# A change to a kernel

A Trainium2 kernel in raw Bass. Each change is traced through the code before it is run; then its result is given, and at the end why.

## The inputs

The reference program's inputs, by name, type and shape:

~~~text
x: float32 [16, 256, 320]
ctx_2048: float32 [16, 256, 512]
fside_S_0: float32 [256]
L0_xattn_Wq: float32 [320, 320]
L0_xattn_Wk: float32 [512, 320]
L0_xattn_Wv: float32 [512, 320]
L0_xattn_Wk_ip: float32 [512, 320]
L0_xattn_Wv_ip: float32 [512, 320]
L0_xattn_Wout: float32 [320, 320]
L0_xattn_bout: float32 [320]
L1_xattn_W_q: float32 [320, 320]
L1_xattn_W_k: float32 [512, 320]
L1_xattn_W_v: float32 [512, 320]
L1_xattn_W_k_ip: float32 [512, 320]
L1_xattn_W_v_ip: float32 [512, 320]
L1_xattn_W_out: float32 [320, 320]
L1_xattn_b_out: float32 [320]
~~~

## The kernel

This version passes the check below.

~~~python
from contextlib import ExitStack
import concourse.bass as bass
from concourse import mybir
F32 = mybir.dt.float32
F32R = mybir.dt.float32r
BF16 = mybir.dt.bfloat16
ALU = mybir.AluOpType
ACT = mybir.ActivationFunctionType
AX = mybir.AxisListType
B, S, C, CD, H, D = 16, 256, 320, 512, 20, 16
T = 256
HG = 4
SLOT = 32
CC = [(0, 107), (107, 107), (214, 106)]
MT = [(0, 128), (128, 128), (256, 64)]
KC = CD // 128
Q_PARTS = (0, 0, 0, 1, 1, 2)
K_PARTS = (0, 1, 2, 0, 1, 0)
KQ = 16 * len(Q_PARTS)
NATK = KQ
TRK = KQ + 4
LEAD = 11
SCALE = float(D) ** -0.5
EPS = 1e-12
class Plan:
    ENGINES = ("sync", "gpsimd", "scalar", "vector", "tensor")
    def __init__(self, per):
        self.ops = {e: [] for e in self.ENGINES}
        self.count, self.at, self.seen = {}, {}, {e: {} for e in self.ENGINES}
        self.period, self.per = -1, per
        self.starts = {}
    def start(self, period):
        self.period = period
        self.starts[period] = dict(self.count)
    def op(self, eng, fn, need=(), done=None, step=1):
        waits = []
        for label in need:
            if label is None:
                continue
            if label not in self.at:
                idx = label[1][0] if isinstance(label[1], tuple) else label[1]
                assert idx < 0, label
                continue
            kind, value = self.at[label]
            if self.seen[eng].get(kind, 0) < value:
                self.seen[eng][kind] = value
                waits.append((kind, value))
        if done is not None:
            kind, idx = done
            self.count[kind] = self.count.get(kind, 0) + step
            self.at[done] = (kind, self.count[kind])
            self.at[(kind.rstrip("01"), idx)] = (kind, self.count[kind])
            done = kind
        self.ops[eng].append((self.period, tuple(waits), fn, done, step))
    def same(self, p, q, grow):
        for e in self.ENGINES:
            a = [o for o in self.ops[e] if o[0] == p]
            b = [o for o in self.ops[e] if o[0] == q]
            if len(a) != len(b):
                return False
            for x, y in zip(a, b):
                if x[3] != y[3] or [w[0] for w in x[1]] != [w[0] for w in y[1]]:
                    return False
                if any(v + (q - p) * grow.get(k, 0) != w for (k, v), (_, w) in zip(x[1], y[1])):
                    return False
        return True
    def emit(self, nc, ctx):
        last = max(self.starts)
        first = None
        for f in range(1, last):
            grow = {k: self.starts[f + 1].get(k, 0) - self.starts[f].get(k, 0) for k in self.count}
            ends = [p for p in range(f + 1, last) if all(self.same(f, q, grow) for q in range(f + 1, p + 1))]
            if ends:
                first, end = f, ends[-1]
                break
        assert first is not None and end - first >= 4, (first, last)
        sems = {k: ctx.enter_context(nc.semaphore("s_" + k)) for k in self.count}
        block = ctx.enter_context(nc.Block())
        def run(eng, period, i):
            for p, waits, fn, done, step in self.ops[eng[0]]:
                if p != period:
                    continue
                for k, v in waits:
                    eng[1].wait_ge(sems[k], v if i is None else v + i * grow[k])
                ins = fn(eng[1], (lambda b: b) if i is None else (lambda b: b + i * self.per))
                if done is not None:
                    ins.then_inc(sems[done], step)
        def program(name, e):
            for p in range(-1, first):
                run((name, e), p, None)
            if any(o[0] == first for o in self.ops[name]):
                with e.Fori(0, end - first + 1) as i:
                    run((name, e), first, i)
            for p in range(end + 1, last + 2):
                run((name, e), p, None)
        @block.sync
        def _(e):
            program("sync", e)
            for k, v in self.count.items():
                if k.startswith("store"):
                    e.wait_ge(sems[k], v)
        @block.gpsimd
        def _(e):
            program("gpsimd", e)
        @block.scalar
        def _(e):
            program("scalar", e)
        @block.vector
        def _(e):
            program("vector", e)
        @block.tensor
        def _(e):
            program("tensor", e)
def xattn_layer(nc, ctx, first_layer, x_nat, x_t, ctx_t, mask, wq, wk, wv, wki, wvi, wout, bias,
                ident_h, sel_h, kmask_h, vmask_h, parts_h, y_nat, y_t):
    NT = 77 if first_layer else T - 4
    NI = T - NT
    L0 = first_layer
    def sb(name, shape, dt=F32):
        return ctx.enter_context(nc.sbuf_tensor(name + ("_0" if L0 else "_1"), shape, dt))
    def bank(name):
        return ctx.enter_context(nc.psum_tensor(name + ("_0" if L0 else "_1"), [128, 512], F32))
    WQ = sb("WQ", [128, 3, C])
    WO = sb("WO", [128, 3, C])
    WK, WKI, WV, WVI = (sb(n, [128, KC, C]) for n in ("WK", "WKI", "WV", "WVI"))
    BIAS = sb("BIAS", [128, C])
    IDENT = sb("IDENT", [128, 128])
    MASK = sb("MASK", [128, 2])
    XT = sb("XT", [128, 2, 3, S])
    CT = sb("CT", [128, 2, KC, T])
    XN = sb("XN", [128, 2, 2, C])
    QKF = sb("QKF", [128, 3, 2 * S])
    RES = sb("RES", [128, 2 * S])
    PARTS = sb("PARTS", [128, 3, 3, 2 * S], BF16)
    QS = sb("QS", [TRK, 2, H, S], BF16)
    KS = sb("KS", [TRK, 2, H, T], BF16)
    MX = sb("MX", [128, 2, 2, 8])
    NH = sb("NH", [8, 2, 2, S], BF16)
    NP = 8
    P = sb("P", [128, NP, 2 * S])
    PVS = sb("PVS", [128, 2 * S])
    ON = sb("ON", [128, 2, 2 if L0 else 1, 2, H * SLOT])
    HS = sb("HS", [128, 2, C])
    HT = sb("HT", [128, 3, S])
    Y = sb("Y", [128, 2, C])
    XB = sb("XB", [128, 2, C])
    R1 = sb("R1", [128, 2, 2, H])
    VB = sb("VB", [128, 2, 2, H, SLOT])
    if L0:
        VA = sb("VA", [NT, 2, H, SLOT])
        CZ = sb("CZ", [128, KC, 128])
        IPONE = sb("IPONE", [128, H])
        G0 = sb("G0", [NT, T])
        TPM = sb("TPM", [128, 4, 2])
        TP = sb("TP", [128, 2, NT])
        TPN = sb("TPN", [128, 2, NT])
        TPT = sb("TPT", [NT, S])
        SN = sb("SN", [128, 2, 2, NI])
        ST = sb("ST", [128, 2, 2 * S])
        TMP = sb("TMP", [128, 2, 2, NI])
        TA = sb("TA", [128, 2, 2 * S])
        YT = sb("YT", [128, 3, S])
    else:
        GH = sb("GH", [128, 2, 4, 128], F32R)
        GL = sb("GL", [128, 2, 3, 128], F32R)
        NS = 4
        PH = sb("PH", [128, NS, 2 * S], F32R)
        PM = sb("PM", [128, NS, 2 * S])
        E21 = sb("E21", [128, SLOT])
        ONES = sb("ONES", [128, 128])
        ZP = sb("ZP", [128, 2, 2 * S])
        ZS = sb("ZS", [128, NP, S])
        SQ = sb("SQ", [128, KC, 4])
        CIP = sb("CIP", [128, KC, 80])
        RN = sb("RN", [128, 3, 4])
        RNI = sb("RNI", [128, 2, 4])
        KMASK = sb("KMASK", [128, 8, 4])
        KBD = sb("KBD", [128, 3, 8, 4])
        VMASK = sb("VMASK", [80, C])
        VIP = sb("VIP", [80, 2, C])
        SC = sb("SC", [128, 2, 2, 80])
        HALF = sb("HALF", [128, 2, H])
        NRM = sb("NRM", [128, 4, 2, H])
        FU = sb("FU", [128, 6, 2, 80])
        FM = sb("FM", [128, 4, 2, H])
        PT = sb("PT", [80, S])
    NAT = [bank(f"NAT{k}") for k in range(2)]
    TR = [bank(f"TR{k}") for k in range(2)]
    PV = bank("PV")
    n_misc = 3 if L0 else 2
    MISC = [bank(f"MISC{k}") for k in range(n_misc)]
    if not L0:
        GP = bank("GP")
    pl = Plan(2)
    op = pl.op
    qk_bank = {}
    misc_state = {"n": 0, "last": [None] * n_misc}
    def misc():
        k = misc_state["n"] % n_misc
        misc_state["n"] += 1
        return k, misc_state["last"][k]
    def free_after(k, label):
        misc_state["last"][k] = label
    def setup():
        n_w = 0
        def load(dst, src):
            op("sync", lambda e, bx: e.dma_start(dst, src), done=("w", 0), step=16)
        for c, (c0, cn) in enumerate(CC):
            load(WQ[0:cn, c, :], wq[c0:c0 + cn, :])
            load(WO[0:cn, c, :], wout[c0:c0 + cn, :])
        for w_sb, w_dr in ((WK, wk), (WKI, wki), (WV, wv), (WVI, wvi)):
            load(w_sb[:, :, :], w_dr.rearrange("(k p) n -> p k n", p=128))
        load(BIAS[:, :], bias)
        load(IDENT[:, :], ident_h)
        load(MASK[:, :], mask)
        for par in range(2):
            load(KS[KQ:TRK, par, :, :], sel_h)
        if not L0:
            load(KMASK[:, :, :], kmask_h)
            load(VMASK[:, :], vmask_h)
        ms = lambda ap, v: op("vector", lambda e, bx: e.memset(ap, v), done=("init", 0))
        ms(QS[KQ:TRK, :, :, :], 0.0)
        ms(VB[:, :, :, :, :], 0.0)
        if L0:
            ms(VA[:, :, :, :], 0.0)
            op("vector", lambda e, bx: e.memset(VA[:, :, :, D:D + 1], 1.0), need=[("init", 0)], done=("init", 0))
            ms(G0[:, :], 0.0)
            ms(CZ[:, :, :], 0.0)
            load(IPONE[:, :], vmask_h)
            op("vector", lambda e, bx: e.tensor_copy(VB[:, :, 0, :, D], IPONE[:, :].unsqueeze(1).broadcast_to([128, 2, H])),
               need=[("w", 0), ("init", 0)], done=("init", 0))
            op("vector", lambda e, bx: e.memset(VB[:, :, 1, :, D:D + 1], 1.0), need=[("init", 0)], done=("init", 0))
        else:
            ms(KS[0:KQ, :, :, NT:T], 0.0)
            ms(GH[:, :, :, :].bitcast(F32), 0.0)
            ms(GL[:, :, :, :].bitcast(F32), 0.0)
            ms(E21[:, :], 0.0)
            ms(ONES[:, :], 1.0)
            ms(HALF[:, :, :], 0.5)
            ms(KBD[:, :, :, :], 0.0)
            op("vector", lambda e, bx: e.memset(E21[:, 21:22], 1.0), need=[("init", 0)], done=("init", 0))
            op("vector", lambda e, bx: e.memset(VB[:, :, 0, :, D:D + 1], 1.0), done=("init", 0))
            op("vector", lambda e, bx: e.memset(VB[0:NT - 128, :, 1, :, D:D + 1], 1.0), done=("init", 0))
        op("tensor", lambda e, bx: e.transpose(MISC[0][:, 0:128], IDENT[:, :], IDENT[:, :]),
           need=[("w", 0), ("init", 0)], done=("warm", 0))
    READY = [("w", 0), ("init", 0)]
    def loads(b):
        p = b % 2
        for c, (c0, cn) in enumerate(CC):
            op("sync", lambda e, bx, c=c, c0=c0, cn=cn: e.dma_start(XT[0:cn, p, c, :], x_t[bx(b), c0:c0 + cn, :]),
               need=[("qk", (b - 2, 2))], done=(f"ld{p}", b), step=16)
        op("sync", lambda e, bx: e.dma_start(CT[:, p, :, :], ctx_t[bx(b)].rearrange("(k q) t -> q k t", q=128)),
           need=[("ctlast", b - 2), ("ctpool", b - 2)], done=(f"ld{p}", b), step=16)
    def load_residual(b):
        p = b % 2
        op("sync", lambda e, bx: e.dma_start(XN[:, p, :, :], x_nat[bx(b)].rearrange("(a q) c -> q a c", q=128)),
           need=[("xb", b - 2)], done=(f"xn{p}", b), step=16)
    def group(out, pairs, need, done=None):
        for n, (lhs, rhs) in enumerate(pairs):
            op("tensor", lambda e, bx, n=n, lhs=lhs, rhs=rhs: e.matmul(
                out, lhs, rhs, start=(n == 0), stop=(n == len(pairs) - 1)),
               need=need if n == 0 else (), done=done if n == len(pairs) - 1 else None)
    def project_q(b, m):
        p, (m0, mn) = b % 2, MT[m]
        qk_bank[m], last = misc()
        group(MISC[qk_bank[m]][0:mn, 0:S], [(WQ[0:cn, c, m0:m0 + mn], XT[0:cn, p, c, :]) for c, (_, cn) in enumerate(CC)],
              READY + [("ld", b), last])
        free_after(qk_bank[m], ("qkh", (b, m)))
    def project_k(b, m):
        p, (m0, mn), k = b % 2, MT[m], qk_bank[m]
        group(MISC[k][0:mn, S:S + NT], [(WK[:, c, m0:m0 + mn], CT[:, p, c, 0:NT]) for c in range(KC)], ())
        group(MISC[k][0:mn, S + NT:S + T], [(WKI[:, c, m0:m0 + mn], CT[:, p, c, NT:T]) for c in range(KC)], (),
              ("qk", (b, m)))
        op("scalar", lambda e, bx: e.copy(QKF[0:mn, m, :], MISC[k][0:mn, :]),
           need=[("qk", (b, m)), ("parts", (b - 1, m)), ("qkfread", b - 1)], done=("qkf", (b, m)))
        op("scalar", lambda e, bx: e.copy(PARTS[0:mn, m, 0, :], MISC[k][0:mn, :]),
           need=[("spill", b - 1)], done=("qkh", (b, m)))
        op("gpsimd", lambda e, bx: e.tensor_tensor(RES[0:mn, :], QKF[0:mn, m, :], PARTS[0:mn, m, 0, :], ALU.subtract),
           need=[("qkh", (b, m)), ("parts", (b, m - 1) if m else (b - 1, 2))], done=("split", (b, m)))
    def split_rest(b, m):
        mn = MT[m][1]
        op("scalar", lambda e, bx: e.copy(PARTS[0:mn, m, 1, :], RES[0:mn, :]), need=[("split", (b, m))], done=("split2", (b, m)))
        op("gpsimd", lambda e, bx: e.tensor_tensor(PARTS[0:mn, m, 2, :], RES[0:mn, :], PARTS[0:mn, m, 1, :], ALU.subtract),
           need=[("split2", (b, m))], done=("parts", (b, m)))
    def spill_parts(b):
        p = b % 2
        for m, (m0, mn) in enumerate(MT):
            for qk in range(2):
                op("sync", lambda e, bx, m=m, m0=m0, mn=mn, qk=qk: e.dma_start(
                    parts_h[p, qk, :, m0:m0 + mn, :].rearrange("j r t -> r j t"),
                    PARTS[0:mn, m, :, qk * S:(qk + 1) * S]),
                   need=[("parts", (b, m)), ("stack", b - 2)], done=("spill", b), step=16)
    def stack_parts(b):
        p = b % 2
        for r in range(len(Q_PARTS)):
            for qk, dst, parts, n in ((0, QS, Q_PARTS, S), (1, KS, K_PARTS, T if L0 else NT)):
                op("sync", lambda e, bx, r=r, qk=qk, dst=dst, parts=parts, n=n: e.dma_start(
                    dst[16 * r:16 * r + 16, p, :, 0:n],
                    parts_h[p, qk, parts[r], :, 0:n].rearrange("(h d) t -> d h t", d=D)),
                   need=[("spill", b), ("trans", 20 * (b - 2) + 19)] + READY, done=(f"stack{p}", b), step=16)
    def project_v(b, which):
        p = b % 2
        k, last = misc()
        tag = ("vmm", (b, which))
        need = READY + [("ld", b), last] + ([("cz", b)] if L0 else [])
        if L0:
            lhs, w, n, dst = {
                0: (lambda c: CT[:, p, c, 0:NT], WV, NT, VA[:, p, :, 0:D]),
                1: (lambda c: CZ[:, c, :], WVI, 128, VB[:, p, 0, :, 0:D]),
                2: (lambda c: CT[:, p, c, 128:T], WVI, 128, VB[:, p, 1, :, 0:D]),
            }[which]
        else:
            lhs, w, n, dst = {
                0: (lambda c: CT[:, p, c, 0:128], WV, 128, VB[:, p, 0, :, 0:D]),
                1: (lambda c: CT[:, p, c, 128:NT], WV, NT - 128, VB[0:NT - 128, p, 1, :, 0:D]),
            }[which]
        group(MISC[k][0:n, 0:C], [(lhs(c), w[:, c, :]) for c in range(KC)], need, tag)
        src = MISC[k][0:n, 0:C].rearrange("p (h d) -> p h d", d=D)
        op("scalar", lambda e, bx: e.copy(dst, src), need=[tag, ("pv", (b - 2, 4))] + READY, done=("v", b))
        pl.at[("vs", (b, which))] = pl.at[("v", b)]
        free_after(k, ("vs", (b, which)))
        if which == (2 if L0 else 1):
            pl.at[("ctlast", b)] = pl.at[tag]
    def clear_text(b):
        op("gpsimd", lambda e, bx: e.tensor_copy(CZ[:, :, NT:128], CT[:, b % 2, :, NT:128]),
           need=READY + [("ld", b), ("ctlast", b - 1)], done=("cz", b))
        pl.at[("ctpool", b)] = pl.at[("cz", b)]
    def text_logits(b):
        k, last = misc()
        for a in range(2):
            group(MISC[k][:, a * NT:(a + 1) * NT],
                  [(QKF[0:mn, m, a * 128:(a + 1) * 128], QKF[0:mn, m, S:S + NT]) for m, (_, mn) in enumerate(MT)],
                  [("qkf", (b, 2)), last], ("tl", b))
        pl.at[("qkfread", b)] = pl.at[("tl", b)]
        lg = MISC[k][:, 0:2 * NT].rearrange("p (a t) -> p a t", a=2)
        op("vector", lambda e, bx: e.tensor_reduce(TPM[:, 0, :], lg, AX.X, ALU.max, negate=True),
           need=[("tl", b), ("tpn", b - 1)], done=("tmax", b))
        op("vector", lambda e, bx: e.tensor_scalar(TPM[:, 1, :], TPM[:, 0, :], SCALE, None, ALU.mult),
           need=[("tmax", b), ("texp", b - 1)], done=("tbias", b))
        for a in range(2):
            op("scalar", lambda e, bx, a=a: e.activation(TP[:, a, :], MISC[k][:, a * NT:(a + 1) * NT], ACT.Exp,
                                                         bias=TPM[:, 1, a:a + 1], scale=SCALE,
                                                         accum_out=TPM[:, 2, a:a + 1]),
               need=[("tbias", b), ("tpn", b - 1)], done=("texp", b))
        free_after(k, ("texp", b))
        op("vector", lambda e, bx: e.reciprocal(TPM[:, 3, :], TPM[:, 2, :]), need=[("texp", b), ("tpn", b - 1)], done=("trz", b))
        op("vector", lambda e, bx: e.tensor_tensor(TPN[:, :, :], TP[:, :, :],
                                                   TPM[:, 3, :].unsqueeze(2).broadcast_to([128, 2, NT]), ALU.mult),
           need=[("trz", b), ("tpt", b - 1)], done=("tpn", b))
    def gram_text_ip(b):
        k, last = misc()
        group(MISC[k][0:NT, 0:NI], [(CT[:, b % 2, c, 0:NT], CT[:, b % 2, c, NT:T]) for c in range(KC)],
              READY + [("ld", b), last], ("g0", b))
        op("scalar", lambda e, bx: e.mul(G0[:, NT:T], MISC[k][0:NT, 0:NI], 0.5),
           need=[("g0", b), ("stmm", b - 1)] + READY, done=("g0s", b))
        free_after(k, ("g0s", b))
    def probs_t(b):
        k, last = misc()
        for a in range(2):
            op("tensor", lambda e, bx, a=a: e.transpose(MISC[k][0:NT, a * 128:(a + 1) * 128], TPN[:, a, :], IDENT[:, :]),
               need=[("tpn", b), last], done=("tpt", b))
        op("scalar", lambda e, bx: e.copy(TPT[:, :], MISC[k][0:NT, 0:S]), need=[("tpt", b), ("stmm", b - 1)], done=("tpts", b))
        free_after(k, ("tpts", b))
    def sem_natural(b):
        k, last = misc()
        for a in range(2):
            group(MISC[k][:, a * NI:(a + 1) * NI], [(TPT[:, a * 128:(a + 1) * 128], G0[:, NT:T])],
                  [("tpts", b), ("g0s", b), last], ("snmm", b))
        op("scalar", lambda e, bx: e.copy(SN[:, b % 2, :, :], MISC[k][:, 0:2 * NI].rearrange("p (a t) -> p a t", a=2)),
           need=[("snmm", b), ("max", 20 * (b - 2) + 19)], done=("sn", b))
        free_after(k, ("sn", b))
    def sem_transposed(b):
        k, last = misc()
        for a in range(2):
            group(MISC[k][:, a * S:(a + 1) * S], [(G0[:, a * 128:(a + 1) * 128], TPT[:, :])], [last], ("stmm", b))
        op("scalar", lambda e, bx: e.copy(ST[:, b % 2, :], MISC[k][:, :]),
           need=[("stmm", b), ("sadd", 20 * (b - 2) + 19)], done=("st", b))
        free_after(k, ("st", b))
    def gram(b, which):
        p = b % 2
        k, last = misc()
        need = READY + [("ld", b), last]
        if which == 0:
            group(MISC[k][:, 0:128], [(CT[:, p, c, 0:128], CT[:, p, c, 0:128]) for c in range(KC)], need)
            group(MISC[k][:, 128:132], [(CT[:, p, c, 0:128], CT[:, p, c, NT:T]) for c in range(KC)], (), ("gr", (b, 0)))
            jobs = [(0, slice(0, 128), MISC[k][:, 0:128])]
            n, c0, tt = 128, 128, 0
        else:
            n, c0, tt = NT - 128, NT, 1
            group(MISC[k][0:n, 0:T], [(CT[:, p, c, 128:NT], CT[:, p, c, :]) for c in range(KC)], need, ("gr", (b, 1)))
            jobs = [(1, slice(0, 128), MISC[k][0:n, 0:128]), (2, slice(0, n), MISC[k][0:n, 128:NT])]
        op("scalar", lambda e, bx: e.copy(VB[0:n, p, tt, :, D + 1:D + 5],
                                          MISC[k][0:n, c0:c0 + 4].unsqueeze(1).broadcast_to([n, H, 4])),
           need=[("gr", (b, which)), ("pv", (b - 2, 4))] + READY, done=("vc", b))
        for blk, cols, src in jobs:
            op("scalar", lambda e, bx, blk=blk, cols=cols, src=src: e.copy(GH[0:n, p, blk, cols], src),
               need=[("gpmm", 20 * (b - 2) + 19)], done=("gh", b))
        for blk, cols, src in jobs:
            op("vector", lambda e, bx, blk=blk, cols=cols, src=src: e.tensor_tensor(
                GL[0:n, p, blk, cols], src, GH[0:n, p, blk, cols].bitcast(F32), ALU.subtract),
               need=[("gh", b), ("gpmm", 20 * (b - 2) + 19)], done=("gl", b))
        pl.at[("gl", (b, which))] = pl.at[("gl", b)]
        free_after(k, ("gl", (b, which)))
    def gram_mirror(b):
        p, n = b % 2, NT - 128
        k, last = misc()
        op("tensor", lambda e, bx: e.transpose(MISC[k][:, 0:n], GH[0:n, p, 1, :].bitcast(F32), IDENT[0:n, 0:n]),
           need=[("gh", b), last], done=("g12", b))
        op("scalar", lambda e, bx: e.copy(GH[:, p, 3, 0:n], MISC[k][:, 0:n]),
           need=[("g12", b), ("gpmm", 20 * (b - 2) + 19)], done=("g12s", b))
        op("vector", lambda e, bx: e.tensor_scalar(GL[0:n, p, 1, :], GL[0:n, p, 1, :].bitcast(F32), 2.0, None, ALU.mult),
           need=[("gl", b)], done=("gl2", b))
        free_after(k, ("g12s", b))
    def ip_copies(b):
        p = b % 2
        ipc = CT[:, p, :, NT:T]
        op("gpsimd", lambda e, bx: e.tensor_tensor(SQ[:, :, :], ipc, ipc, ALU.mult),
           need=READY + [("ld", b), ("rnmm", b - 1)], done=("cip", b))
        op("gpsimd", lambda e, bx: e.tensor_copy(CIP[:, :, :].rearrange("p k (h n) -> p k h n", n=4),
                                                 ipc.unsqueeze(2).broadcast_to([128, KC, H, 4])),
           need=[("vipmm", b - 1)], done=("cip", b))
        pl.at[("ctpool", b)] = pl.at[("cip", b)]
    def ip_values(b):
        k, last = misc()
        group(MISC[k][0:80, 0:C], [(CIP[:, c, :], WVI[:, c, :]) for c in range(KC)], [("cip", b), last], ("vipmm", b))
        op("vector", lambda e, bx: e.tensor_tensor(VIP[:, b % 2, :], MISC[k][0:80, 0:C], VMASK[:, :], ALU.mult),
           need=READY + [("vipmm", b), ("ipmm", (b - 2, 1))], done=("vip", b))
        free_after(k, ("vip", b))
    def ip_norms(b):
        k, last = misc()
        group(MISC[k][:, 0:4], [(ONES[:, :], SQ[:, c, :]) for c in range(KC)], [("cip", b), last], ("rnmm", b))
        op("vector", lambda e, bx: e.tensor_copy(RN[:, 0, :], MISC[k][:, 0:4]), need=[("rnmm", b), ("rn", (b - 1, 1))], done=("rn", (b, 0)))
        free_after(k, ("rn", (b, 0)))
        op("gpsimd", lambda e, bx: e.tensor_tensor(RN[:, 1, :], RN[:, 0, :], HALF[:, 0, 0:4], ALU.pow),
           need=READY + [("rn", (b, 0)), ("rn", (b - 1, 2))], done=("rn1", b))
    def invert_ip_norms(b):
        op("vector", lambda e, bx: e.tensor_scalar(RN[:, 2, :], RN[:, 1, :], EPS, None, ALU.max),
           need=[("rn1", b), ("rn", (b - 1, 2))], done=("rn", (b, 1)))
        op("vector", lambda e, bx: e.reciprocal(RNI[:, b % 2, :], RN[:, 2, :]), need=[("rn", (b, 1)), ("fu", (b - 2, 0))], done=("rn", (b, 2)))
    def ip_keys(b):
        op("vector", lambda e, bx: e.tensor_tensor(
            KBD[:, 0:2, :, :], KMASK[:, :, :].unsqueeze(1).broadcast_to([128, 2, 8, 4]),
            QKF[:, 0:2, S + NT:S + T].unsqueeze(2).broadcast_to([128, 2, 8, 4]), ALU.mult),
           need=READY + [("qkf", (b, 2)), ("scmm", b - 1)], done=("kbd", b))
        op("vector", lambda e, bx: e.tensor_tensor(
            KBD[0:64, 2, :, :], KMASK[0:64, :, :], QKF[0:64, 2, S + NT:S + T].unsqueeze(1).broadcast_to([64, 8, 4]),
            ALU.mult), done=("kbd", b))
    def ip_scores(b):
        k, last = misc()
        for a in range(2):
            for m, (_, mn) in enumerate(MT):
                w = mn // 4
                group(MISC[k][:, a * 80 + m * 32:a * 80 + m * 32 + w],
                      [(QKF[0:mn, m, a * 128:(a + 1) * 128], KBD[0:mn, m, 0:w // 4, :])],
                      [("kbd", b), last], ("scmm", b))
        pl.at[("qkfread", b)] = pl.at[("scmm", b)]
        op("vector", lambda e, bx: e.tensor_scalar(SC[:, b % 2, :, :], MISC[k][:, 0:160].rearrange("p (a n) -> p a n", a=2),
                                                   SCALE, None, ALU.mult),
           need=[("scmm", b), ("fu", (b - 2, 1))], done=("sc", b))
        free_after(k, ("sc", b))
    def maxima(s):
        b, h = divmod(s, H)
        p, k, gp, j = b % 2, s % 2, (s // HG) % 2, h % HG
        for a in range(2):
            op("tensor", lambda e, bx, a=a: e.matmul(
                NAT[k][:, a * T:(a + 1) * T], QS[0:NATK, p, h, a * 128:(a + 1) * 128], KS[0:NATK, p, h, :],
                start=True, stop=True),
               need=READY + [("stack", b), ("max", s - 2)], done=("nat", s))
        v = NAT[k][:, :].rearrange("p (a t) -> p a t", a=2)
        op("vector", lambda e, bx: e.tensor_reduce(MX[:, gp, :, j], v[:, :, 0:NT], AX.X, ALU.max),
           need=[("nat", s), ("mxt", s // HG - 2)] + ([("sn", b), ("max", s - 2)] if L0 else []),
           done=None if L0 else ("max", s))
        if L0:
            for a in range(2):
                op("vector", lambda e, bx, a=a: e.tensor_tensor_reduce(
                    TMP[:, k, a, :], v[:, a, NT:T], SN[:, p, a, :], 1.0, -3.0e38, ALU.add, ALU.max,
                    MX[:, gp, a, HG + j:HG + j + 1]), done=("max", s))
    def max_rows(g):
        b, hg = divmod(g, H // HG)
        gp, p = g % 2, b % 2
        w = 8 if L0 else 4
        if L0:
            k, last = misc()
            rows = MISC[k][0:w, 0:S]
        else:
            rows, last = PV[0:w, S:2 * S], ("nm", g - 1)
        for a in range(2):
            op("tensor", lambda e, bx, a=a: e.transpose(rows[:, a * 128:(a + 1) * 128], MX[:, gp, a, 0:w], IDENT[:, :]),
               need=[("max", HG * g + HG - 1), last], done=("mxt", g))
        op("scalar", lambda e, bx: e.mul(NH[0:w, gp, 0, :], rows, -1.0),
           need=[("mxt", g), ("mrow", g - 2)], done=("nh", g))
        op("vector", lambda e, bx: e.scalar_tensor_tensor(NH[0:w, gp, 1, :], rows, -1.0, NH[0:w, gp, 0, :],
                                                          ALU.mult, ALU.subtract),
           need=[("nh", g)], done=("nm", g))
        if L0:
            free_after(k, ("nm", g))
        for part in range(2):
            for grp in range(w // HG):
                r = KQ + 2 * part + grp
                op("sync", lambda e, bx, part=part, grp=grp, r=r: e.dma_start(
                    QS[r:r + 1, p, HG * hg:HG * hg + HG, :], NH[HG * grp:HG * grp + HG, gp, part, :]),
                   need=READY + [("nm", g), ("trans", HG * (g - 10) + 3)], done=(f"mrow{gp}", g), step=16)
    def exponentials(s):
        b, h = divmod(s, H)
        p, k = b % 2, s % 2
        for a in range(2):
            op("tensor", lambda e, bx, a=a: e.matmul(
                TR[k][:, a * S:(a + 1) * S], KS[0:TRK, p, h, a * 128:(a + 1) * 128], QS[0:TRK, p, h, :],
                start=True, stop=True),
               need=READY + [("stack", b), ("mrow", s // HG), ("sadd" if L0 else "exp", s - 2)], done=("trans", s))
        if L0:
            op("vector", lambda e, bx: e.tensor_tensor(TA[:, k, :], TR[k][:, :], ST[:, p, :], ALU.add),
               need=[("trans", s), ("st", b), ("exp", s - 2)], done=("sadd", s))
        op("scalar", lambda e, bx: e.activation(P[:, s % NP, :], TA[:, k, :] if L0 else TR[k][:, :], ACT.Exp, scale=SCALE),
           need=[("sadd" if L0 else "trans", s), ("pv", divmod((s - NP) // HG, H // HG))],
           done=("exp", s))
    def split_exponentials(s):
        r, k = s % NP, s % NS
        op("scalar", lambda e, bx: e.copy(PH[:, k, :], P[:, r, :]), need=[("exp", s), ("gpmm", s - NS)], done=("ph", s))
    def multipliers(s):
        r, k = s % NP, s % NS
        op("vector", lambda e, bx: e.scalar_tensor_tensor(
            PM[:, k, :], P[:, r, :], 2.0, PH[:, k, :].bitcast(F32), ALU.mult, ALU.subtract),
           need=[("ph", s), ("zp", s - NS)], done=("pm", s))
    def quadratic(s):
        b, h = divmod(s, H)
        p, k = b % 2, s % NS
        n2 = NT - 128
        p0, p1 = PH[:, k, 0:S], PH[0:n2, k, S:2 * S]
        group(GP[:, 0:S], [(GH[:, p, 0, :], p0), (GL[:, p, 0, :], p0), (GH[0:n2, p, 1, :], p1), (GL[0:n2, p, 1, :], p1)],
              [("gl2", b), ("g12s", b),
               ("zp", s - 1) if s else ("ph", 0)])
        group(GP[:, S:2 * S], [(GH[:, p, 3, :], p0), (GH[0:n2, p, 2, :], p1), (GL[0:n2, p, 2, :], p1)], (), ("gpmm", s))
        op("vector", lambda e, bx: e.tensor_tensor(ZP[:, s % 2, :], GP[:, :], PM[:, k, :], ALU.mult),
           need=[("gpmm", s), ("pm", s), ("zs", s - 2)], done=("zp", s))
        op("gpsimd", lambda e, bx: e.tensor_tensor(ZS[:, s % NP, :], ZP[:, s % 2, 0:S], ZP[:, s % 2, S:2 * S], ALU.add),
           need=[("zp", s), ("pv", divmod((s - NP) // HG, H // HG))], done=("zs", s))
    def weighted_sums(g):
        b, hg = divmod(g, H // HG)
        p = b % 2
        lab = ("pv", (b, hg))
        need = [("exp", HG * g + HG - 1), ("v", b), ("pvs", g - 1)]
        rounds = []
        if L0:
            rounds.append([(PV[SLOT * j:SLOT * (j + 1), 0:S], VA[:, p, HG * hg + j, :], P[0:NT, (HG * g + j) % NP, 0:S], True, True)
                           for j in range(HG)])
            for tt in range(2):
                rounds.append([(PV[SLOT * j:SLOT * (j + 1), S:2 * S], VB[:, p, tt, HG * hg + j, :],
                                P[:, (HG * g + j) % NP, tt * S:(tt + 1) * S], tt == 0, tt == 1) for j in range(HG)])
        else:
            need.append(("vc", b))
            need.append(("zs", HG * g + HG - 1))
            for tt in range(2):
                rounds.append([(PV[SLOT * j:SLOT * (j + 1), 0:S], VB[:, p, tt, HG * hg + j, :],
                                P[:, (HG * g + j) % NP, tt * S:(tt + 1) * S], tt == 0, False) for j in range(HG)])
            rounds.append([(PV[SLOT * j:SLOT * (j + 1), 0:S], E21[:, :], ZS[:, (HG * g + j) % NP, :], False, True)
                           for j in range(HG)])
        flat = [x for r in rounds for x in r]
        for n, (out, lhs, rhs, st, sp) in enumerate(flat):
            op("tensor", lambda e, bx, out=out, lhs=lhs, rhs=rhs, st=st, sp=sp: e.matmul(out, lhs, rhs, start=st, stop=sp),
               need=need if n == 0 else (), done=lab if n == len(flat) - 1 else None)
        w = 2 * S if L0 else S
        op("scalar", lambda e, bx: e.copy(PVS[:, 0:w], PV[:, 0:w]), need=[lab, ("ont", g - 1)], done=("pvs", g))
    def to_natural(g):
        b, hg = divmod(g, H // HG)
        k, last = misc()
        n = 4 if L0 else 2
        for a in range(n):
            op("tensor", lambda e, bx, a=a: e.transpose(MISC[k][:, a * 128:(a + 1) * 128], PVS[:, a * 128:(a + 1) * 128], IDENT[:, :]),
               need=[("pvs", g), last], done=("ont", g))
        op("scalar", lambda e, bx: e.copy(
            ON[:, b % 2, 0:n // 2, :, 128 * hg:128 * (hg + 1)],
            MISC[k][:, 0:n * 128].rearrange("p (v a n) -> p v a n", v=n // 2, a=2)),
           need=[("ont", g), ("hs", b - 2)], done=("on", g))
        free_after(k, ("on", g))
    def on_view(b, v):
        return ON[:, b % 2, v, :, :].rearrange("p a (h s) -> p a h s", s=SLOT)
    def residual(b):
        op("gpsimd", lambda e, bx: e.tensor_tensor(XB[:, :, :], XN[:, b % 2, :, :],
                                                   BIAS[:, :].unsqueeze(1).broadcast_to([128, 2, C]), ALU.add),
           need=READY + [("xn", b), ("y", (b - 1, 1))], done=("xb", b))
    HSV = HS[:, :, :].rearrange("p a (h d) -> p a h d", d=D)
    def combine_l0(b):
        A_, B_ = on_view(b, 0), on_view(b, 1)
        g = 5 * b + 4
        op("vector", lambda e, bx: e.reciprocal(R1[:, 0, :, :], A_[:, :, :, D]), need=[("on", g), ("hs", b - 1)], done=("cmb", (b, 0)))
        op("vector", lambda e, bx: e.reciprocal(R1[:, 1, :, :], B_[:, :, :, D]), done=("cmb", (b, 1)))
        for a in range(2):
            op("vector", lambda e, bx, a=a: e.tensor_scalar(R1[:, 1, a, :], R1[:, 1, a, :], MASK[:, a:a + 1], None, ALU.mult),
               need=READY + [("cmb", (b, 1))], done=("cmb", (b, 2)))
        bc = lambda v: R1[:, v, :, :].unsqueeze(3).broadcast_to([128, 2, H, D])
        for v, X in enumerate((A_, B_)):
            op("gpsimd", lambda e, bx, v=v, X=X: e.tensor_tensor(X[:, :, :, 0:D], X[:, :, :, 0:D], bc(v), ALU.mult),
               need=[("cmb", (b, 2))], done=("cmb", (b, 3)))
        op("gpsimd", lambda e, bx: e.tensor_tensor(HSV, A_[:, :, :, 0:D], B_[:, :, :, 0:D], ALU.add),
           need=[("cmb", (b, 3)), ("hst", (b - 1, 1))], done=("hs", b))
    def combine_l1(b, stage):
        A_ = on_view(b, 0)
        g = 5 * b + 4
        V = lambda fn, need=(), done=None: op("vector", fn, need=need, done=done) if stage == now[0] else None
        q = b % 2
        now = [0]
        rz = R1[:, 0, :, :]
        V(lambda e, bx: e.reciprocal(rz, A_[:, :, :, D]), [("on", g), ("hs", b - 1), ("fu", (b - 1, 0))], ("cmb", (b, 0)))
        V(lambda e, bx: e.tensor_scalar(NRM[:, 0, :, :], A_[:, :, :, D + 5], 0.0, None, ALU.max), [("nrm", b - 1)], ("cmb", (b, 1)))
        if stage == 0:
          op("gpsimd", lambda e, bx: e.tensor_tensor(NRM[:, 1, :, :], NRM[:, 0, :, :], HALF[:, :, :], ALU.pow),
           need=READY + [("cmb", (b, 1)), ("cmb", (b - 1, 2))], done=("nrm", b))
        now[0] = 1
        V(lambda e, bx: e.tensor_tensor(NRM[:, 2, :, :], NRM[:, 1, :, :], rz, ALU.mult), [("nrm", b), ("cmb", (b - 1, 3))], ("cmb", (b, 2)))
        V(lambda e, bx: e.tensor_scalar(NRM[:, 2, :, :], NRM[:, 2, :, :], EPS, None, ALU.max), [("cmb", (b, 2))], ("cmb", (b, 3)))
        V(lambda e, bx: e.reciprocal(NRM[:, 3, :, :], NRM[:, 2, :, :]), [("cmb", (b, 3)), ("cmb", (b - 1, 5))], ("cmb", (b, 4)))
        V(lambda e, bx: e.scalar_tensor_tensor(NRM[:, 3, :, :], NRM[:, 3, :, :], 0.5, rz, ALU.mult, ALU.mult), [("cmb", (b, 4))], ("cmb", (b, 5)))
        F = lambda i: FU[:, i, :, :].rearrange("p a (h n) -> p a h n", n=4)
        V(lambda e, bx: e.tensor_tensor(F(0), A_[:, :, :, D + 1:D + 5], NRM[:, 3, :, :].unsqueeze(3).broadcast_to([128, 2, H, 4]), ALU.mult),
          [("cmb", (b, 5)), ("fu", (b - 1, 0))], ("f1", b))
        V(lambda e, bx: e.tensor_tensor(FU[:, 1, :, :].rearrange("p a (h n) -> p (a h) n", n=4),
                                        FU[:, 0, :, :].rearrange("p a (h n) -> p (a h) n", n=4),
                                        RNI[:, q, :].unsqueeze(1).broadcast_to([128, 2 * H, 4]), ALU.mult),
          [("f1", b), ("rn", (b, 2)), ("fu", (b - 1, 1))], ("fu", (b, 0)))
        V(lambda e, bx: e.tensor_tensor(FU[:, 2, :, :], FU[:, 1, :, :], SC[:, q, :, :], ALU.add), [("fu", (b, 0)), ("sc", b), ("fu", (b - 1, 2))], ("fu", (b, 1)))
        V(lambda e, bx: e.tensor_reduce(FM[:, 0, :, :], F(2), AX.X, ALU.max), [("fu", (b, 1)), ("fu", (b - 1, 2))], ("f2", b))
        V(lambda e, bx: e.tensor_tensor(F(3), F(2), FM[:, 0, :, :].unsqueeze(3).broadcast_to([128, 2, H, 4]), ALU.subtract),
          [("f2", b), ("fexp", b - 1)], ("fu", (b, 2)))
        if stage == 1:
          op("scalar", lambda e, bx: e.activation(FU[:, 4, :, :], FU[:, 3, :, :], ACT.Exp), need=[("fu", (b, 2)), ("fu", (b - 1, 4))], done=("fexp", b))
        now[0] = 2
        V(lambda e, bx: e.tensor_reduce(FM[:, 1, :, :], F(4), AX.X, ALU.add), [("fexp", b), ("fu", (b - 1, 3))], ("f3", b))
        V(lambda e, bx: e.reciprocal(FM[:, 2, :, :], FM[:, 1, :, :]), [("f3", b), ("fu", (b - 1, 3))], ("f4", b))
        for a in range(2):
            V(lambda e, bx, a=a: e.tensor_scalar(FM[:, 3, a, :], FM[:, 2, a, :], MASK[:, a:a + 1], None, ALU.mult),
              READY + [("f4", b), ("fu", (b - 1, 4))], ("fu", (b, 3)))
        V(lambda e, bx: e.tensor_tensor(F(5), F(4), FM[:, 3, :, :].unsqueeze(3).broadcast_to([128, 2, H, 4]), ALU.mult),
          [("fu", (b, 3)), ("ptt", b - 1)], ("fu", (b, 4)))
        V(lambda e, bx: e.tensor_tensor(HSV, A_[:, :, :, 0:D], rz.unsqueeze(3).broadcast_to([128, 2, H, D]), ALU.mult),
          [("hst", (b - 1, 1))], ("tx", b))
    def ip_probs_t(b):
        k, last = misc()
        for a in range(2):
            op("tensor", lambda e, bx, a=a: e.transpose(MISC[k][0:80, a * 128:(a + 1) * 128], FU[:, 5, a, :], IDENT[:, :]),
               need=[("fu", (b, 4)), last], done=("ptt", b))
        op("scalar", lambda e, bx: e.copy(PT[:, :], MISC[k][0:80, 0:S]), need=[("ptt", b), ("ipmm", (b - 1, 1))], done=("pt", b))
        free_after(k, ("pt", b))
    def ip_out(b, a):
        k, last = misc()
        group(MISC[k][:, 0:C], [(PT[:, a * 128:(a + 1) * 128], VIP[:, b % 2, :])], [("pt", b), ("vip", b), last], ("ipmm", (b, a)))
        op("vector", lambda e, bx: e.tensor_tensor(HS[:, a, :], HS[:, a, :], MISC[k][:, 0:C], ALU.add),
           need=[("ipmm", (b, a)), ("tx", b)], done=("hs", b))
        pl.at[("hsa", (b, a))] = pl.at[("hs", b)]
        free_after(k, ("hsa", (b, a)))
    def hs_t(b, a):
        k, last = misc()
        for c, (c0, cn) in enumerate(CC):
            op("tensor", lambda e, bx, c=c, c0=c0, cn=cn: e.transpose(MISC[k][0:cn, c * 128:(c + 1) * 128], HS[:, a, c0:c0 + cn], IDENT[:, :]),
               need=[("hs", b), last], done=("hst", (b, a)))
        src = MISC[k][0:106, 0:384].rearrange("p (c q) -> p c q", c=3)
        op("scalar", lambda e, bx: e.copy(HT[0:106, :, a * 128:(a + 1) * 128], src),
           need=[("hst", (b, a)), ("omm", (b - 1, 1))], done=("ht", (b, a)))
        op("scalar", lambda e, bx: e.copy(HT[96:107, 0:2, a * 128:(a + 1) * 128],
                                          MISC[k][96:107, 0:256].rearrange("p (c q) -> p c q", c=2)),
           need=[("ht", (b, a))], done=("ht2", (b, a)))
        free_after(k, ("ht2", (b, a)))
    def project_out(b, a):
        k, last = misc()
        group(MISC[k][:, 0:C], [(HT[0:cn, c, a * 128:(a + 1) * 128], WO[0:cn, c, :]) for c, (_, cn) in enumerate(CC)],
              [("ht2", (b, a)), last], ("omm", (b, a)))
        op("vector", lambda e, bx: e.tensor_tensor(Y[:, a, :], MISC[k][:, 0:C], XB[:, a, :], ALU.add),
           need=[("omm", (b, a)), ("xb", b), ("store", b - 1)] + ([("ytt", (b - 1, 1))] if L0 else []), done=("y", (b, a)))
        free_after(k, ("y", (b, a)))
        if a == 1:
            op("sync", lambda e, bx: e.dma_start(y_nat[bx(b)].rearrange("(a q) c -> q a c", q=128), Y[:, :, :]),
               need=[("y", (b, 1))], done=("store", b), step=16)
    def y_transposed(b, a):
        k, last = misc()
        for c, (c0, cn) in enumerate(CC):
            op("tensor", lambda e, bx, c=c, c0=c0, cn=cn: e.transpose(MISC[k][0:cn, c * 128:(c + 1) * 128], Y[:, a, c0:c0 + cn], IDENT[:, :]),
               need=[("y", (b, a)), last], done=("ytt", (b, a)))
        op("scalar", lambda e, bx: e.copy(YT[0:106, :, a * 128:(a + 1) * 128], MISC[k][0:106, 0:384].rearrange("p (c q) -> p c q", c=3)),
           need=[("ytt", (b, a)), ("storet", b - 1)], done=("yt", (b, a)))
        op("scalar", lambda e, bx: e.copy(YT[96:107, 0:2, a * 128:(a + 1) * 128], MISC[k][96:107, 0:256].rearrange("p (c q) -> p c q", c=2)),
           need=[("yt", (b, a))], done=("yt2", (b, a)))
        free_after(k, ("yt2", (b, a)))
        if a == 1:
            for c, (c0, cn) in enumerate(CC):
                op("sync", lambda e, bx, c=c, c0=c0, cn=cn: e.dma_start(y_t[bx(b), c0:c0 + cn, :], YT[0:cn, c, :]),
                   need=[("yt2", (b, 1))], done=("storet", b), step=16)
    agenda = {}
    def at(slot, fn, *args):
        agenda.setdefault(slot, []).append((fn, args))
    for b in range(B):
        base = H * (b - 1)
        at(base - 13, loads, b)
        for m, (q, k) in enumerate(((-6, -5), (-4, -2), (-1, 0)) if L0 else ((-10, -8), (-4, -3), (-2, 0))):
            at(base + q, project_q, b, m)
            at(base + k, project_k, b, m)
            at(base + k + L0, split_rest, b, m)
        at(base + 1, spill_parts, b)
        at(base + 2, stack_parts, b)
        if L0:
            at(base, clear_text, b)
            at(base + 2, text_logits, b)
            at(base + 3, gram_text_ip, b)
            at(base + 4, project_v, b, 0)
            at(base + 5, probs_t, b)
            at(base + 6, sem_natural, b)
            at(base + 6, sem_transposed, b)
            at(base + 8, project_v, b, 1)
            at(base + 10, project_v, b, 2)
        else:
            at(base, ip_copies, b)
            at(base + 4, gram, b, 0)
            at(base + 5, gram, b, 1)
            at(base + 6, project_v, b, 0)
            at(base + 7, gram_mirror, b)
            at(base + 8, project_v, b, 1)
            at(base + 8, ip_keys, b)
            at(base + 8, ip_norms, b)
            at(base + 11, invert_ip_norms, b)
            at(base + 11, ip_scores, b)
            at(base + 14, ip_values, b)
        base = H * b
        for s in range(base, base + H):
            at(s - LEAD, maxima, s)
            at(s, exponentials, s)
            if not L0:
                at(s, split_exponentials, s)
                at(s + 1, multipliers, s)
                at(s + 2, quadratic, s)
        for hg in range(H // HG):
            g = b * (H // HG) + hg
            at(HG * g + HG - LEAD + 1, max_rows, g)
            at(HG * g + HG + (1 if L0 else 3), weighted_sums, g)
            at(HG * g + HG + (3 if L0 else 5), to_natural, g)
        base += H
        at(base - 4, load_residual, b)
        at(base + (2 if L0 else 3), residual, b)
        if L0:
            at(base + 4, combine_l0, b)
            at(base + 7, hs_t, b, 0)
            at(base + 7, hs_t, b, 1)
            at(base + 11, project_out, b, 0)
            at(base + 12, project_out, b, 1)
            at(base + 14, y_transposed, b, 0)
            at(base + 15, y_transposed, b, 1)
        else:
            at(base + 7, combine_l1, b, 0)
            at(base + 10, combine_l1, b, 1)
            at(base + 11, combine_l1, b, 2)
            at(base + 12, ip_probs_t, b)
            at(base + 13, ip_out, b, 0)
            at(base + 13, ip_out, b, 1)
            at(base + 14, hs_t, b, 0)
            at(base + 14, hs_t, b, 1)
            at(base + 21, project_out, b, 0)
            at(base + 22, project_out, b, 1)
    setup()
    rank = {maxima: 0, max_rows: 1, exponentials: 2, split_exponentials: 2, multipliers: 1.5, quadratic: 3, weighted_sums: 4, to_natural: 5, project_k: 4.5}
    for slot in sorted(agenda):
        if slot >= 0 and slot % (2 * H) == 0:
            pl.start(slot // (2 * H))
        for fn, args in sorted(agenda[slot], key=lambda x: rank.get(x[0], 6)):
            fn(*args)
    assert misc_state["n"] // B * 2 % n_misc == 0 and 2 * H % NP == 0
    pl.emit(nc, ctx)
def build(nc, a, out):
    x1 = nc.dram_tensor("x1", (B, S, C), F32, kind="Internal").ap()
    x1_t = nc.dram_tensor("x1_t", (B, C, S), F32, kind="Internal").ap()
    parts = nc.dram_tensor("qk_parts", (2, 2, 3, C, S), BF16, kind="Internal").ap()
    with ExitStack() as ctx:
        xattn_layer(nc, ctx, True, a["x"], a["x_t"], a["ctx_t"], a["mask"],
                    a["L0_xattn_Wq"], a["L0_xattn_Wk"], a["L0_xattn_Wv"], a["L0_xattn_Wk_ip"], a["L0_xattn_Wv_ip"],
                    a["L0_xattn_Wout"], a["bias0"], a["ident"], a["sel0"], None, a["ip_rows"], parts, x1, x1_t)
    with ExitStack() as ctx:
        xattn_layer(nc, ctx, False, x1, x1_t, a["ctx_t"], a["mask"],
                    a["L1_xattn_W_q"], a["L1_xattn_W_k"], a["L1_xattn_W_v"], a["L1_xattn_W_k_ip"], a["L1_xattn_W_v_ip"],
                    a["L1_xattn_W_out"], a["bias1"], a["ident"], a["sel1"], a["kmask"], a["vmask"], parts, out, None)
def kernel(**inputs):
    import numpy as np
    import ml_dtypes
    import concourse.bacc as _bacc
    from concourse.bass_utils import run_bass_kernel_spmd as _run
    arr = {k: np.ascontiguousarray(v) for k, v in inputs.items()}
    ctx2048 = arr.pop("ctx_2048")
    arr["x_t"] = np.ascontiguousarray(arr["x"].transpose(0, 2, 1))
    arr["ctx_t"] = np.ascontiguousarray(ctx2048.transpose(0, 2, 1))
    arr["bias0"] = np.ascontiguousarray(np.broadcast_to(arr.pop("L0_xattn_bout"), (128, C)))
    arr["bias1"] = np.ascontiguousarray(np.broadcast_to(arr.pop("L1_xattn_b_out"), (128, C)))
    arr["ident"] = np.eye(128, dtype=np.float32)
    for n, nt in ((0, 77), (1, T - 4)):
        s = np.zeros((4, H, T), np.float32)
        s[0::2, :, :nt] = 1
        if n == 0:
            s[1::2, :, nt:] = 1
        arr[f"sel{n}"] = s.astype(ml_dtypes.bfloat16)
    arr["ip_rows"] = np.repeat((np.arange(128) >= 77).astype(np.float32)[:, None], H, axis=1)
    arr["mask"] = np.ascontiguousarray(arr.pop("fside_S_0").reshape(2, 128).T)
    arr["kmask"] = np.ascontiguousarray(np.repeat((np.arange(128)[:, None] // D == np.arange(8)[None, :])
                                                  .astype(np.float32)[:, :, None], 4, axis=2))
    arr["vmask"] = (np.arange(80)[:, None] // 4 == np.arange(C)[None, :] // D).astype(np.float32)
    nc = _bacc.Bacc("TRN2", target_bir_lowering=False, num_devices=1)
    arrays, args = {}, {}
    for name, v in arr.items():
        arrays[f"in_{name}"] = v
        args[name] = nc.dram_tensor(f"in_{name}", v.shape, mybir.dt.from_np(v.dtype), kind="ExternalInput").ap()
    out = nc.dram_tensor("out_0", (B, S, C), F32, kind="ExternalOutput").ap()
    build(nc, args, out)
    r = _run(nc, [arrays], core_ids=[0])
    return r.results[0]["out_0"]
~~~

## The check

Each version is built for the chip and then run in the instruction-level simulator with its race detector on. The run must end, and the outputs must be finite and agree with the reference within bounds. A version can fail by a data race, a semaphore race, a deadlock, NaN or inf, wrong values, a read of memory that it has not written, or a refusal by the build. The simulator fills memory that was never written with NaN and refuses most reads of bytes that still belong to an earlier tile. The race detector takes semaphore waits and drains, with what follows from them, as order. Queue order serves between TensorE's matmuls and transposes, except in the row-tile case below; on another engine it does not order a compute instruction's write after an earlier compute instruction's read, whatever the distance. It also counts as data races, when nothing orders them, two engines on one PSUM bank and 32-partition quadrant, reads included; two matmuls from different row tiles of one tiling mode into one bank and quadrant; and two Pool instructions in which different Q7 cores both read or both write the same 16 partitions, the cores being counted from each operand's start partition. A wait on an engine's compute instruction covers its earlier compute instructions. Most reads of SBUF or PSUM bytes last written under another tensor's name are refused, padding included.

## Change 1, to the kernel above

~~~diff
--- before.py
+++ after.py
@@ -486,9 +486,15 @@
             rows, last = PV[0:w, S:2 * S], ("nm", g - 1)
         for a in range(2):
             op("tensor", lambda e, bx, a=a: e.transpose(rows[:, a * 128:(a + 1) * 128], MX[:, gp, a, 0:w], IDENT[:, :]),
-               need=[("max", HG * g + HG - 1), last], done=("mxt", g))
+               need=[("max", HG * g + HG - 1), last, None if L0 else ("pvs", g - 4)], done=("mxt", g))
         op("scalar", lambda e, bx: e.mul(NH[0:w, gp, 0, :], rows, -1.0),
            need=[("mxt", g), ("mrow", g - 2)], done=("nh", g))
+        nh_rows["last"] = rows, (k if L0 else None)
+    def max_rows_low(g):
+        b, hg = divmod(g, H // HG)
+        gp, p = g % 2, b % 2
+        w = 8 if L0 else 4
+        rows, k = nh_rows["last"]
         op("vector", lambda e, bx: e.scalar_tensor_tensor(NH[0:w, gp, 1, :], rows, -1.0, NH[0:w, gp, 0, :],
                                                           ALU.mult, ALU.subtract),
            need=[("nh", g)], done=("nm", g))
@@ -500,6 +506,7 @@
                 op("sync", lambda e, bx, part=part, grp=grp, r=r: e.dma_start(
                     QS[r:r + 1, p, HG * hg:HG * hg + HG, :], NH[HG * grp:HG * grp + HG, gp, part, :]),
                    need=READY + [("nm", g), ("trans", HG * (g - 10) + 3)], done=(f"mrow{gp}", g), step=16)
+    nh_rows = {}
     def exponentials(s):
         b, h = divmod(s, H)
         p, k = b % 2, s % 2
@@ -540,6 +547,8 @@
         p = b % 2
         lab = ("pv", (b, hg))
         need = [("exp", HG * g + HG - 1), ("v", b), ("pvs", g - 1)]
+        if not L0:
+            need.append(("nm", min(g + 3, B * H // HG - 1)))
         rounds = []
         if L0:
             rounds.append([(PV[SLOT * j:SLOT * (j + 1), 0:S], VA[:, p, HG * hg + j, :], P[0:NT, (HG * g + j) % NP, 0:S], True, True)
@@ -693,7 +702,7 @@
         for m, (q, k) in enumerate(((-6, -5), (-4, -2), (-1, 0)) if L0 else ((-10, -8), (-4, -3), (-2, 0))):
             at(base + q, project_q, b, m)
             at(base + k, project_k, b, m)
-            at(base + k + L0, split_rest, b, m)
+            at(base + k + 1, split_rest, b, m)
         at(base + 1, spill_parts, b)
         at(base + 2, stack_parts, b)
         if L0:
@@ -729,6 +738,7 @@
         for hg in range(H // HG):
             g = b * (H // HG) + hg
             at(HG * g + HG - LEAD + 1, max_rows, g)
+            at(HG * g + HG - LEAD + 1, max_rows_low, g)
             at(HG * g + HG + (1 if L0 else 3), weighted_sums, g)
             at(HG * g + HG + (3 if L0 else 5), to_natural, g)
         base += H
@@ -754,7 +764,7 @@
             at(base + 21, project_out, b, 0)
             at(base + 22, project_out, b, 1)
     setup()
-    rank = {maxima: 0, max_rows: 1, exponentials: 2, split_exponentials: 2, multipliers: 1.5, quadratic: 3, weighted_sums: 4, to_natural: 5, project_k: 4.5}
+    rank = {maxima: 0, max_rows: 1, exponentials: 2, split_exponentials: 2, multipliers: 1.5, quadratic: 3, weighted_sums: 4, to_natural: 5, project_k: 4.5, max_rows_low: 3.5}
     for slot in sorted(agenda):
         if slot >= 0 and slot % (2 * H) == 0:
             pl.start(slot // (2 * H))
~~~

### Trace

Step 1. Hunks in order.
- `max_rows`: the transposes gain `None if L0 else ("pvs", g - 4)` (tensor queue, PV bank in L1). The function now ends after the ScalarE `nh` copy and stores `rows` and `k` in `nh_rows["last"]`.
- `max_rows_low`: takes over the VectorE `nm` op (NH part 1), `free_after` in L0, and the `mrow` DMAs into QS.
- `nh_rows = {}` is created in the layer body.
- `weighted_sums`: in L1, adds a wait on `("nm", min(g + 3, B * H // HG - 1))`.
- `split_rest`: offset `k + L0` becomes `k + 1`. L0 is unchanged; L1 moves one slot later (PARTS, RES).
- Agenda and rank: `max_rows_low` goes in the slot of `max_rows`, at rank 3.5.

Step 2. Python names. In L1 `k` is unbound in `max_rows`, but `(k if L0 else None)` never evaluates it there. `max_rows_low` defines `b, hg, gp, p, w, rows, k`, which are all that its body uses. `nh_rows` is bound before any agenda call runs. Could another `max_rows` overwrite "last" first? One slot holds at most one group: slot 4g-6, and the next group is four slots later. The low half runs in the same slot, so the pair is matched.

Step 3. MISC bookkeeping in L0. `free_after(k, ("nm", g))` now runs later, so a `misc()` call in between would see a stale label. Ranks between 1 and 3.5 are `multipliers`, `exponentials`, `split_exponentials` and `quadratic`, and none calls `misc()`. The next user of bank k therefore gets `("nm", g)` as `last`. `nm` waits for `nh`, so both readers of that bank are covered.

Step 4. Do the new labels exist when asked for? `max_rows(g)` is at slot 4g-6. `pvs(g-4)` is recorded at 4(g-4)+7 = 4g-9, which is earlier. For g=0..3 the label is negative and is skipped by the `idx < 0` branch. `weighted_sums(g)` is at 4g+7 and `max_rows_low(g+3)` at 4(g+3)-6 = 4g+6, earlier. First trip: g=0, slot 7, nm(3) from slot 6. Middle: g=40, slot 167, nm(43) from slot 166. Last: g=79 gives min(82, 79)=79, recorded at slot 310. No assertion fires.

Step 5. Deadlock? Each wait takes a value already recorded when its op is added, so it points backwards in one global emission order, and each queue follows that order. nm(g+3) needs nh(g+3), which needs mxt, then max(4g+15), emitted at slot 4g+4. None of these needs pv(g). The chain has no cycle.

Step 6. PV bank in L1, the central question. Accessors are: the transposes of g (TensorE, quadrant 0, columns 256..511), `nh` (ScalarE read), `nm` (VectorE read), the matmuls of `weighted_sums` (TensorE, all quadrants), and `pvs` (ScalarE read). The PSUM page of the Trainium skill says that two engines on one bank and quadrant collide even at disjoint columns, reads included. Trace around G=10:
- Slot 31: `weighted_sums(6)`, then pvs(6).
- Slot 33: `to_natural(6)`; TensorE waits `("pvs", 6)`.
- Slot 34: transposes(10). Their pvs(6) wait is already in `seen`, so none is emitted, yet the order holds.
- nh(10) waits mxt(10); nm(10) waits nh(10).
- Slot 35: `weighted_sums(7)` waits `("nm", min(10, 79))`.
- pvs(7) waits pv(7).
- Slot 38: transposes(11) have `last` = nm(10), covered.

Every adjacent pair is ordered. The delay of `nm` past zp does not let `weighted_sums` begin early, because the added need closes that.

Step 7. Tail of PV. The last transposes are g=79 at slot 310. `weighted_sums(76)` at 311 waits nm(79). Groups 77..79 find it in `seen`, and no later PV row read exists. Closed.

Step 8. Accumulation bits. The transposes fall between complete matmul groups on the same in-order queue; each group's first matmul per quadrant has `start=True`. MX transposes and the VB, E21 matmuls all contract over 128 partitions, so no row-tile split arises.

Step 9. NH and QS. nh(g) waits mrow(g-2), so the NH slot is free; nm(g), writing part 1, waits nh(g) and inherits that. The DMA waits `("nm", g)`. nh(g+2) waits mrow(g), which follows nm(g)'s read of part 0. On sync, ranks 1.5 to 3 issue nothing, so the DMA order there is unchanged. `exponentials` of group g begins at slot 4g, after mrow(g) is recorded at 4g-6. The QS reuse wait `("trans", HG * (g - 10) + 3)` is the same group two batches back.

Step 10. VectorE ops that now precede nm in their slot. They are `multipliers`, `sadd` (L0) and zp. Did any rely on nm's wait for nh? `sadd` names trans, st and exp(s-2). `pm` names ph(s) and zp(s-4). zp names gpmm, pm and zs(s-2). A less direct case: PH[k] is read by pm(s) and rewritten by ph(s+4), whose waits are exp(s+4) and gpmm(s). quadratic(s+1) at slot s+3 waits zp(s), which waits pm(s), and it precedes trans(s+4) on TensorE; exp(s+4) waits that. P[r] is rewritten only after pv, which follows zs, zp and pm. Nothing there went through nm.

Step 11. `split_rest` in L1: slots base-7, base-2, base+1. `project_k(b,1)` at base-3 needs parts(b,0) from base-7. `project_k(b,2)` at base needs parts(b,1) from base-2. `project_k(b+1,0)` at base+12 needs parts(b,2) from base+1. `spill_parts` shares slot base+1 with `split_rest(b,2)`; both have rank 6, and the m loop inserts `split_rest` first, so the stable sort keeps parts(b,2) ahead of the spill. Otherwise the spill would have hit the assertion.

Step 12. Data of that move. RES is rewritten only after `("parts", ...)`, which follows the ScalarE split2 read. The QKF rewrite waits parts(b-1,m). PARTS part 0 waits spill(b-1), and parts 1 and 2 come after it: split2 waits split, which waits qkh. On gpsimd, `ip_copies` at base now comes before parts(b,2); its operands SQ, CIP and CT are disjoint from RES and PARTS, and every operand starts at partition 0, so core ownership matches.

Step 13. Loop folding. `same` compares waits across periods of 40 slots. The TensorE nm wait moves from transposes(g+1) to `weighted_sums(g-2)` in every steady period. The min clamp first acts for g=77 at slot 315, in period 7; folded periods end by 6, since maxima thin out in period 7. `split_rest` offsets are the same for each batch, and b=15's slots 273 and 278 sit in period 6 like their counterparts; 281 is in the tail. A range of at least five periods, 1 or 2 to 6, should remain.

Step 14. Semaphores. `nm` still has one VectorE incrementer, and `mrow0` and `mrow1` still have at most one group in flight, through nh's wait on mrow(g-2). Operand shapes and memories are unchanged, and no space is added.

Step 15. Weighing. No fault was found. The riskiest access is nm's delayed VectorE read of PV against the next `weighted_sums`. It is closed by `need.append(("nm", min(g + 3, B * H // HG - 1)))`, and on the other side by the pvs wait before the transposes. The values computed are unchanged. The forecast is a pass, with small residual risk in a transitive order missed elsewhere.

Verdict before the run: it passes the check (chance of passing: 94 in 100).

### Result

The version passed the check.

## Why change 1 passed

A near version failed with a data race:

~~~text
PsumBankConflict: PSUM bank conflict (core 0): PE WRITE(PV_1) and the earlier Activation READ(PV_1) both use PSUM bank 4, partitions 0-31, and nothing orders them: the earlier instruction is Activation instruction #1023 and engine PE is only synchronized with Activation instructions through #1022.
Prior Instruction I-6970 : ACT Activation wait:S[s_mrow1]>=32 out=[dt.bfloat16@NH_1_set+512:[[1024, 4], [1, 256]]] in=[dt.float32@PV_1_set+256:[[512, 4], [1, 256]], 0, -1, 0] func=ActivationFunctionType.Identity  update:S[s_nh]++1
[cut]
~~~

From that version to this one:

~~~diff
--- before.py
+++ after.py
@@ -487,5 +487,5 @@
         for a in range(2):
             op("tensor", lambda e, bx, a=a: e.transpose(rows[:, a * 128:(a + 1) * 128], MX[:, gp, a, 0:w], IDENT[:, :]),
-               need=[("max", HG * g + HG - 1), last], done=("mxt", g))
+               need=[("max", HG * g + HG - 1), last, None if L0 else ("pvs", g - 4)], done=("mxt", g))
         op("scalar", lambda e, bx: e.mul(NH[0:w, gp, 0, :], rows, -1.0),
            need=[("mxt", g), ("mrow", g - 2)], done=("nh", g))
@@ -548,4 +548,6 @@
         lab = ("pv", (b, hg))
         need = [("exp", HG * g + HG - 1), ("v", b), ("pvs", g - 1)]
+        if not L0:
+            need.append(("nm", min(g + 3, B * H // HG - 1)))
         rounds = []
         if L0:
~~~

The weak place is bank PV in layer 1. In slot 4g+6, `nh` (ScalarE) and `nm` (VectorE) of group g+3 read `PV[0:w, S:2 * S]`; in slot 4g+7 `weighted_sums(g)` writes the bank from TensorE.

In the passing kernel `nm` had rank 1, ahead of that slot's `quadratic(4g+4)`. TensorE's wait for zp(4g+4), made by `quadratic(4g+5)` ahead of `weighted_sums(g)`, therefore covered nm(g+3), and through it nh(g+3). At rank 3.5 `nm` comes after that zp, so the cover is gone.

`need.append(("nm", min(g + 3, B * H // HG - 1)))` restores it: `nm` needs `nh`, so one wait orders both readers.

The near version lacks that line. Its message shows an ACT read of PV_1 that updates `s_nh`, #1023, with PE synchronized only through #1022. The PE write is not printed; it is likely the first `weighted_sums` matmul on partitions 0-31.

The other differing line, `("pvs", g - 4)`, adds no order: `to_natural(g-4)` at slot 4g-7 already made TensorE wait for it, before the transposes at 4g-6.

The rule, one bank and quadrant with reads included, is in the check, the message and the Trainium skill's PSUM page.

On a chip. No chip run of this version is shown, and a pass in the simulator leaves that open.

The trace in hindsight. The forecast was right. Step 6 decided it, with step 4 showing that nm(g+3) is recorded one slot before its use and step 5 that the wait closes no cycle.

Step 13 is false in one number: "to `weighted_sums(g-2)`". By `min(g + 3, ...)`, nm(g) is awaited by `weighted_sums(g-3)`, as step 6's own pair of 7 and 10 shows. The folding conclusion stands.

Step 6 mentions the delay of `nm` past zp, but neither it nor step 10 names the TensorE wait on zp(4g+4) that used to cover nm(g+3). Step 15 names only the `nm` read, while the near run flags `nh`; the same wait closes both.

The result settles step 13's doubt that a foldable range "should remain".

To carry over. When a PSUM reader is moved later in its engine's queue, find which waits of the bank's next writer covered it only by queue position (here a wait on a neighbouring zp), and check that a named wait on the moved reader, recorded before the write, replaces them.
